# A change to a kernel

A Trainium2 kernel in Tile. Each change is traced through the code before it is run; then its result is given, and at the end why.

## The inputs

From the reference program:

~~~python
kernel_name = 'mk_conv_seq_d4_conv_nchw192_85d34d'
~~~

The reference program's inputs, by name, type and shape:

~~~text
x: float32 [4, 192, 56, 56]
L0_conv_bn_gamma: float32 [192]
L0_conv_bn_beta: float32 [192]
L0_conv_qkv_w: float32 [576, 192]
L0_conv_qkv_b: float32 [576]
L0_conv_dm_w: float32 [49, 64, 7, 7]
L0_conv_dm_b: float32 [49]
L0_conv_rel_bias: float32 [49, 6]
L0_conv_proj_w: float32 [192, 192]
L0_conv_proj_b: float32 [192]
L0_conv_c1_w: float32 [768, 192]
L0_conv_c1_b: float32 [768]
L0_conv_c2_w: float32 [192, 768]
L0_conv_c2_b: float32 [192]
L1_conv_wg1: float32 [32, 192]
L1_conv_bn2_g: float32 [32]
L1_conv_bn2_b: float32 [32]
L1_conv_bn2_m: float32 [32]
L1_conv_bn2_v: float32 [32]
L1_conv_wg2: float32 [32, 32]
L1_conv_bg2: float32 [32]
L1_conv_beta: float32 [1]
L1_conv_w1d: float32 [192, 192, 3]
L1_conv_b1d: float32 [192]
L1_conv_bn1_g: float32 [192]
L1_conv_bn1_b: float32 [192]
L1_conv_bn1_m: float32 [192]
L1_conv_bn1_v: float32 [192]
L2_conv_n1g: float32 [192]
L2_conv_n1b: float32 [192]
L2_conv_qkv_w: float32 [576, 192]
L2_conv_qkv_b: float32 [576]
L2_conv_temp: float32 [6, 1, 1]
L2_conv_rpb: float32 [225, 6]
L2_conv_proj_w: float32 [192, 192]
L2_conv_proj_b: float32 [192]
L2_conv_hft_w: float32 [192, 1, 3, 3]
L2_conv_hft_b: float32 [192]
L2_conv_n2g: float32 [192]
L2_conv_n2b: float32 [192]
L2_conv_fc1_w: float32 [768, 192]
L2_conv_fc1_b: float32 [768]
L2_conv_sgn_g: float32 [384]
L2_conv_sgn_b: float32 [384]
L2_conv_sg_w: float32 [384, 1, 3, 3]
L2_conv_sg_b: float32 [384]
L2_conv_fc2_w: float32 [192, 384]
L2_conv_fc2_b: float32 [192]
L3_conv_ln_w: float32 [192]
L3_conv_ln_b: float32 [192]
L3_conv_in_proj_w: float32 [384, 192]
L3_conv_conv_w: float32 [192, 1, 3, 3]
L3_conv_conv_b: float32 [192]
L3_conv_x_proj_w: float32 [4, 20, 192]
L3_conv_dt_proj_w: float32 [4, 192, 12]
L3_conv_dt_proj_b: float32 [4, 192]
L3_conv_A_log: float32 [4, 192, 4]
L3_conv_Ds: float32 [4, 192]
L3_conv_out_norm_w: float32 [192]
L3_conv_out_norm_b: float32 [192]
L3_conv_out_proj_w: float32 [192, 192]
~~~

## The kernel

This version passes the check below. Parts that the changes do not touch are left out, as marked.

~~~python
from contextlib import ExitStack
import numpy as np
import concourse.bacc as bacc
import concourse.bass as bass
import concourse.tile as tile
from concourse import mybir
from concourse.bass_utils import run_bass_kernel_spmd
from concourse.masks import make_identity
F32 = mybir.dt.float32
AF = mybir.ActivationFunctionType
ALU = mybir.AluOpType
AX = mybir.AxisListType
PSUM = bass.MemoryType.PSUM
DRAM = bass.MemoryType.DRAM
B, C, H, W = 4, 192, 56, 56
HW = H * W
HALF = 96
CH = 448
NCHUNK = HW // CH
EPS = 1e-5
HEADS, HD, WIN = 6, 32, 7
# ... lines 22 to 26 left out
WS, STRIDE, PADW = 8, 6, 62
NS, DTR, SCH = 4, 12, 784
NSC = HW // SCH
class Pack:
    def __init__(self, p):
        self.p, self.parts, self.at, self.n = p, [], {}, 0
# ... lines 33 to 37 left out
        self.at[name] = (self.n, a.shape)
# ... lines 39 to 64 left out
def pack_layer01(i):
# ... lines 66 to 88 left out
    conv = np.zeros((2, 64, 4, WIN, 2, K49), np.float32)
# ... lines 90 to 114 left out
def pack_layer2(i):
# ... lines 116 to 132 left out
    bias = g("rpb")[idx]
    p128.add("bias", np.tile(bias.transpose(0, 2, 1), (2, 1, 1)))
# ... lines 135 to 147 left out
    for at in (0, 32):
# ... lines 149 to 161 left out
    tiles = {}
# ... lines 163 to 168 left out
def pixels(ap):
    return ap.rearrange("(h p) n -> p h n", p=HALF)
def bcast(ap, axis, n):
    a = ap.unsqueeze(axis)
    shape = list(a.shape)
    shape[axis] = n
    return a.to_broadcast(shape)
def rows2(ap, w=W):
    return ap.rearrange("p (y x) -> p y x", x=w)
class Norm:
    def __init__(self, nc, pool, parts, groups):
# ... lines 180 to 182 left out
        self.eps = pool.tile([parts, 1], F32, name=f"eps_{parts}_{groups}")
        nc.vector.memset(self.eps, EPS)
    def __call__(self, work, psum, tag, src, out):
# ... lines 186 to 189 left out
        mean = psum.tile([P, CH], F32, name="ln_mean", tag=tag)
# ... lines 191 to 195 left out
        sq = work.tile([P, G, CH], F32, name="ln_sq", tag="ln_sq")
        nc.scalar.activation(sq, xc, AF.Square)
        var = psum.tile([P, CH], F32, name="ln_var", tag=tag)
        for k in range(G):
            nc.tensor.matmul(var, self.ones, sq[:, k], start=(k == 0), stop=(k == G - 1))
        rstd = work.tile([P, CH], F32, name="ln_rstd", tag="ln_rstd")
        nc.scalar.activation(rstd, var, AF.Sqrt, bias=self.eps)
        nc.vector.reciprocal(rstd, rstd)
        for k in range(G):
            nc.vector.tensor_mul(out[:, k], like(xc[:, k]), like(rstd))
def dwconv3(nc, dst, pad, w, b):
    for t in range(9):
        src = pad[:, t // 3 : t // 3 + H, t % 3 : t % 3 + W]
        if t == 0:
            nc.vector.tensor_scalar(dst, src, w[:, 0:1], b, ALU.mult, ALU.add)
        else:
            nc.vector.scalar_tensor_tensor(dst, src, w[:, t : t + 1], dst, ALU.mult, ALU.add)
def zero_border(nc, pad):
    n = H + 2
    nc.gpsimd.memset(pad[:, 0:1, :], 0.0)
    nc.gpsimd.memset(pad[:, n - 1 : n, :], 0.0)
    nc.gpsimd.memset(pad[:, 1 : n - 1, 0:1], 0.0)
    nc.gpsimd.memset(pad[:, 1 : n - 1, n - 1 : n], 0.0)
def layers01(tc, x_in, packs, aps, dst):
    nc = tc.nc
    with ExitStack() as ctx:
        const = ctx.enter_context(tc.tile_pool(name="a_const", bufs=1))
        dram = ctx.enter_context(tc.tile_pool(name="a_dram", bufs=1, space=DRAM))
# ... lines 224 to 228 left out
        with tc.tile_pool(name="a_stat", bufs=2) as sp:
            stats = sp.tile([HALF, 2, B * NCHUNK, nc.vector.BN_STATS_DIM], F32, name="stats", bufs=1)
            for b in range(B):
                xs = sp.tile([HALF, 2, HW], F32, name="xs")
                nc.sync.dma_start(xs, pixels(x_in[b]))
                for h in range(2):
                    for c in range(NCHUNK):
                        nc.vector.bn_stats(stats[:, h, b * NCHUNK + c, :], xs[:, h, c * CH : (c + 1) * CH])
# ... lines 237 to 255 left out
        with tc.tile_pool(name="a_ps0", bufs=1, space=PSUM) as ps0, tc.tile_pool(name="a_sb0", bufs=1) as sb0:
# ... lines 257 to 270 left out
            nc.vector.tensor_copy(bnr, bcast(bn_c, 2, 112))
# ... lines 272 to 298 left out
        with tc.tile_pool(name="a_zero", bufs=1) as zp:
# ... lines 300 to 304 left out
        xp = ctx.enter_context(tc.tile_pool(name="a_x", bufs=2))
        p1 = ctx.enter_context(tc.tile_pool(name="a_1", bufs=1))
        p2 = ctx.enter_context(tc.tile_pool(name="a_2", bufs=2))
        ps_conv = ctx.enter_context(tc.tile_pool(name="a_psc", bufs=2, space=PSUM))
        ps_t = ctx.enter_context(tc.tile_pool(name="a_pst", bufs=2, space=PSUM))
        ps_mm = ctx.enter_context(tc.tile_pool(name="a_psm", bufs=2, space=PSUM))
        ps_acc = ctx.enter_context(tc.tile_pool(name="a_psa", bufs=2, space=PSUM))
# ... lines 312 to 314 left out
        def begin(b):
            x = xp.tile([HALF, 2, HW], F32, name="x")
            nc.sync.dma_start(x, pixels(x_in[b]))
            xr = x.rearrange("p h (a y x) -> p h a y x", a=2, x=W)
            for c in range(7):
                xpc = p2.tile([HALF, 2, 4, 2, W], F32, name="xpc", tag="xpc")
                for h in range(2):
                    nc.scalar.copy(xpc[:, h].rearrange("p i a x -> p a i x"), xr[:, h, :, 4 * c : 4 * c + 4, :])
                vt = p2.tile([112, NG, 4, 64], F32, name="vt", tag="vt")
                for j in range(2):
                    pv = ps_mm.tile([112, 2, C], F32, name="pv", tag="mm")
                    for i in range(2):
                        for h in range(2):
                            nc.tensor.matmul(
                                pv[:, i],
                                xpc[:, h, 2 * j + i].rearrange("p a x -> p (a x)"),
                                w["a96.wv"][:, h],
                                start=(h == 0),
                                stop=(h == 1),
                            )
                    nc.vector.tensor_add(
                        vt[:, :, 2 * j : 2 * j + 2, :].rearrange("p g i c -> p i g c"),
                        pv.rearrange("p i (g c) -> p i g c", c=64),
                        bcast(v_bias, 1, 2).rearrange("p i (g c) -> p i g c", c=64),
                    )
                for a in range(2):
                    y0 = 3 + 28 * a + 4 * c
                    nc.sync.dma_start(
                        vmem[b % 2][:, 3 : 3 + W, y0 : y0 + 4, :].rearrange("g x y c -> x g (y c)"),
                        vt[56 * a : 56 * a + 56].rearrange("p g i c -> p g (i c)"),
                    )
            return x
        def logits(x, hd, attn, rsum, slot):
            q = qk_in[hd % 2]
            xr = x.rearrange("p h (i r x) -> p h i r x", r=2, x=W)
            for c in range(4):
                pq = ps_mm.tile([128, 7, W], F32, name="pqk", tag="mm")
# ... lines 352 to 360 left out
                for r in range(2):
                    i0 = 7 * c + 2 - r
                    s = slice(64 * r, 64 * r + 64)
                    nc.scalar.activation(
                        q[s, i0 : i0 + 7, 3 : 3 + W],
                        pq[s],
                        AF.Identity,
                        bias=qk_bias[s, hd : hd + 1],
                        scale=qk_scale[s],
                    )
            s98 = p2.tile([98, 14, 2, W], F32, name="s98", tag="s98")
            for c in range(4):
                pc = ps_conv.tile([98, 7, W], F32, name="pc")
                for m in range(4):
                    for dx in range(WIN):
                        t = m * WIN + dx
                        nc.tensor.matmul(
                            pc,
                            w["a128.conv"][:, t, :],
# ... lines 380 to 383 left out
                y0 = 7 * (c % 2)
                nc.scalar.activation(
                    s98[:, y0 : y0 + 7, c // 2, :], pc, AF.Identity, bias=rel_bias[:, hd : hd + 1]
                )
            for y0, n in ((0, 5), (5, 5), (10, 4)):
                pt = ps_t.tile([112, 5, 98], F32, name="pt")
                for i in range(n):
                    nc.tensor.transpose(
                        pt[:, i, :], s98[:, y0 + i].rearrange("p a x -> p (a x)"), ident[:98, :98]
                    )
                v = pt[:, :n, :].rearrange("p i (r k) -> p (i r) k", k=K49)
                mx = p2.tile([112, 10], F32, name="mx", tag="mx")
                nc.vector.tensor_reduce(mx[:, : 2 * n], v, AX.X, ALU.max)
                nc.vector.tensor_sub(attn[:, slot, 2 * y0 : 2 * (y0 + n), :], v, bcast(mx[:, : 2 * n], 2, K49))
            nc.scalar.activation(attn[:, slot], attn[:, slot], AF.Exp)
            nc.vector.tensor_reduce(rsum[:, slot], attn[:, slot], AX.X, ALU.add)
            nc.vector.reciprocal(rsum[:, slot], rsum[:, slot])
        def aggregate(b, g, attn, o, dxs):
            og = o[:, :, 64 * g : 64 * g + 64].rearrange("p y (h c) -> p y h c", c=HD)
            for dx in dxs:
# ... lines 404 to 409 left out
                for dy in range(WIN):
                    k = dy * WIN + dx
                    vv = v[:, dy : dy + 28, :].rearrange("p y (h c) -> p y h c", c=HD)
                    wt = bcast(attn[:, :, :, k].rearrange("p h y -> p y h"), 3, HD)
# ... lines 414 to 419 left out
        def normalize(g, rsum, o):
            og = o[:, :, 64 * g : 64 * g + 64].rearrange("p y (h c) -> p y h c", c=HD)
            nc.vector.tensor_mul(og, og, bcast(rsum.rearrange("p h y -> p y h"), 3, HD))
        def mlp(x, o):
            xr = x.rearrange("p h (a n) -> p h a n", a=2)
            for c in range(7):
                px = slice(4 * c * W, 4 * (c + 1) * W)
                ot = p2.tile([HALF, 2, 2, 4, W], F32, name="ot", tag="xpc")
                for h in range(2):
                    pt = ps_mm.tile([HALF, 4, 2, W], F32, name="pot", tag="mm")
                    for i in range(4):
                        nc.tensor.transpose(
                            pt[:, i].rearrange("p a x -> p (a x)"),
# ... lines 433 to 435 left out
                    nc.scalar.copy(ot[:, h].rearrange("p a i x -> p i a x"), pt)
                for h in range(2):
                    pp = ps_mm.tile([HALF, 2, CH // 2], F32, name="pp", tag="mm")
                    for k in range(2):
                        nc.tensor.matmul(
                            pp,
# ... lines 442 to 446 left out
                    nc.vector.scalar_tensor_tensor(
                        xr[:, h, :, px], pp, w["a96.proj_b"][:, h : h + 1], xr[:, h, :, px], ALU.add, ALU.add
                    )
                acc = [ps_acc.tile([HALF, 2, CH // 2], F32, name="pacc", tag="acc") for _ in range(2)]
                for m in range(6):
                    ph = ps_mm.tile([128, 2, CH // 2], F32, name="ph", tag="mm")
                    for k in range(2):
                        nc.tensor.matmul(
                            ph,
                            w["a96.c1T"][:, k, 128 * m : 128 * m + 128],
                            xr[:, k, :, px],
# ... lines 458 to 460 left out
                    hm = p2.tile([128, 2, CH // 2], F32, name="hm", tag="hm")
                    nc.scalar.activation(hm, ph, AF.Gelu, bias=w["a128.c1_b"][:, m : m + 1])
# ... lines 463 to 470 left out
                for h in range(2):
                    nc.vector.scalar_tensor_tensor(
                        xr[:, h, :, px], acc[h], w["a96.c2_b"][:, h : h + 1], xr[:, h, :, px], ALU.add, ALU.add
                    )
        def filters(x):
            gs = p1.tile([32, NCHUNK], F32, name="gs")
            for c in range(NCHUNK):
                pg = ps_mm.tile([32, CH], F32, name="pg", tag="mm")
                for h in range(2):
                    nc.tensor.matmul(
                        pg, w["a96.wg1T"][:, h], x[:, h, c * CH : (c + 1) * CH], start=(h == 0), stop=(h == 1)
                    )
                junk = p2.tile([32, CH], F32, name="junk", tag="hm")
                nc.scalar.activation(junk, pg, AF.Relu, bias=t2, scale=s2, accum_out=gs[:, c : c + 1])
# ... lines 485 to 487 left out
            px = ps_mm.tile([32, 1], F32, name="pxg", tag="mm")
            nc.tensor.matmul(px, w["a32.wg2T"], xg, start=True, stop=True)
            xt = p1.tile([32, 1], F32, name="xt")
            nc.scalar.activation(xt, px, AF.Tanh, bias=w["a32.bg2"])
# ... lines 492 to 494 left out
            psum_s = ps_mm.tile([32, 1], F32, name="pxs", tag="mm")
# ... lines 496 to 503 left out
            plo = ps_mm.tile([HALF, 32], F32, name="plo", tag="mm")
# ... lines 505 to 507 left out
            phi = ps_mm.tile([HALF, 32], F32, name="phi", tag="mm")
# ... lines 509 to 511 left out
            for h in range(2):
# ... lines 513 to 518 left out
                mm = p1.tile([HALF, 1], F32, name="m_max", tag="m_max")
                nc.vector.tensor_reduce(mm, mr, AX.X, ALU.max)
                nc.vector.scalar_tensor_tensor(m, mr, mm, m, ALU.is_equal, ALU.mult)
                pt = ps_mm.tile([32, HALF], F32, name="p_oh", tag="mm")
                nc.tensor.transpose(pt, m, ident[:HALF, :HALF])
                mt = p1.tile([32, HALF], F32, name="m_t", tag="m_t")
                nc.vector.tensor_copy(mt, pt)
                pf = ps_mm.tile([HALF, DCT * DCT], F32, name="p_f", tag="mm")
                nc.tensor.matmul(pf, mt, w["a32.basis"], start=True, stop=True)
                nc.vector.tensor_copy(filt[:, h], pf)
        def gate(b, x):
            yv = p1.tile([HALF, 2], F32, name="yv")
            for h in range(2):
                r1 = p1.tile([HALF, H * DCT], F32, name="pool_x")
                nc.vector.tensor_reduce(r1, x[:, h].rearrange("p (n i) -> p n i", i=H // DCT), AX.X, ALU.add)
                r2 = p1.tile([HALF, DCT * DCT], F32, name="pool_y")
                nc.vector.tensor_reduce(
                    r2.rearrange("p (a b) -> p a b", b=DCT),
                    r1.rearrange("p (a i b) -> p a b i", i=H // DCT, b=DCT),
# ... lines 538 to 544 left out
            py = ps_mm.tile([HALF, 2], F32, name="py", tag="mm")
# ... lines 546 to 557 left out
            for h in range(2):
                nc.scalar.activation(x[:, h], x[:, h], AF.Copy, scale=sc[:, h : h + 1])
            nc.sync.dma_start(pixels(dst[b]), x)
        units = [(b, g) for b in range(B) for g in range(NG)]
        xs, tiles = {}, {}
        def prepare(u, slot):
            b, g = units[u]
            if slot == 0:
                if g == 0:
                    xs[b] = begin(b)
# ... lines 568 to 575 left out
        for u, (b, g) in enumerate(units):
            if g == 0:
                o = p1.tile([112, 28, C], F32, name="o", tag="o")
            attn, rsum = tiles.pop(u)
# ... lines 580 to 586 left out
            if g == NG - 1:
                x = xs.pop(b)
# ... lines 589 to 592 left out
def strided(ap, step, n):
    return bass.AP(ap.tensor, ap.offset, [list(ap.ap[0]), [step, n]] + [list(d) for d in ap.ap[1:]])
def layer2(tc, src, packs, aps, dst):
    nc = tc.nc
    with ExitStack() as ctx:
        const = ctx.enter_context(tc.tile_pool(name="b_const", bufs=1))
# ... lines 599 to 605 left out
        with tc.tile_pool(name="b_ps0", bufs=1, space=PSUM) as ps0:
# ... lines 607 to 631 left out
        pp = ctx.enter_context(tc.tile_pool(name="b_p", bufs=1))
        for b in range(B):
            p = pp.tile([HALF, 2, HW], F32, name="p", tag="p")
            with ExitStack() as stage:
                l2_attention(nc, tc, stage, w, ident, ones, norm, src[b], p)
            with ExitStack() as stage:
                l2_mlp(nc, tc, stage, w, norm, norm_z, src[b], p, dst[b])
def l2_attention(nc, tc, stage, w, ident, ones, norm, src, p):
    p1 = stage.enter_context(tc.tile_pool(name="b_a1", bufs=1))
    p2 = stage.enter_context(tc.tile_pool(name="b_a2", bufs=2))
    ps = stage.enter_context(tc.tile_pool(name="b_aps", bufs=3, space=PSUM))
    ps1 = stage.enter_context(tc.tile_pool(name="b_aps1", bufs=1, space=PSUM))
    xn = p1.tile([97, 2, PADW, PADW], F32, name="xn")
    for k in range(2):
        nc.gpsimd.memset(xn[:, k], 0.0)
    nc.gpsimd.memset(xn[HALF:97, 0, 3 : 3 + H, 3 : 3 + W], 1.0)
# ... lines 648 to 650 left out
    for c in range(NCHUNK):
        xl = p2.tile([HALF, 2, 8, W], F32, name="xl", tag="xl")
        nc.sync.dma_start(xl.rearrange("p h y x -> p h (y x)"), pixels(src)[:, :, c * CH : (c + 1) * CH])
        norm(p2, ps, "mm", xl, xn[:HALF, :, 3 + 8 * c : 11 + 8 * c, 3 : 3 + W])
    def project(quads):
        nq = len(quads)
        xw = p2.tile([97, 2, 2, 4, 64], F32, name="xw", tag="xw")
        at = 0
        while at < nq:
            wy, t = divmod(quads[at], 5)
            n = min(nq - at, 5 - t)
            for k in range(2):
                for g in range(2):
                    y, x = STRIDE * (wy + 5 * g), STRIDE * 2 * t
                    nc.gpsimd.tensor_copy(
                        xw[:, k, g, 2 * at : 2 * (at + n)].rearrange("p w (y x) -> p w y x", x=WS),
                        strided(xn[:, k, y : y + WS, x : x + WS], STRIDE, 2 * n),
                    )
            at += n
        q, kk = (p2.tile([HALF, 2, 2, 4, 64], F32, name=n, tag=n) for n in ("q", "k"))
        for h in range(2):
            for wn, t in (("wq", q), ("wk", kk)):
                pq = ps.tile([HALF, 2, 4, 64], F32, name="pq", tag="mm")
# ... lines 674 to 682 left out
                if wn == "wq":
                    nc.scalar.activation(
                        t[:, h, :, : 2 * nq], pq[:, :, : 2 * nq], AF.Copy, scale=w["b96.temp"][:, h : h + 1]
                    )
                else:
                    nc.scalar.copy(t[:, h, :, : 2 * nq], pq[:, :, : 2 * nq])
        v = p2.tile([128, 2, 2, C], F32, name="v", tag="v")
        for i in range(nq):
            pv = ps.tile([128, 2, C], F32, name="pv", tag="mm")
# ... lines 692 to 703 left out
    def softmax(nq, q, kk, h):
        s = ps1.tile([128, 3, 512], F32, name="s", tag="s")
        for hd in range(3):
            c = slice(32 * hd, 32 * hd + 32)
# ... lines 708 to 718 left out
        nc.vector.tensor_add(
            ev,
            s[:, :, : 128 * nq].rearrange("p h (i j) -> p h i j", j=64),
            bcast(w["b128.bias"][:, 3 * h : 3 * h + 3], 2, 2 * nq),
# ... lines 723 to 725 left out
        nc.vector.tensor_sub(ev, ev, bcast(mx[:, :, : 2 * nq], 3, 64))
        nc.scalar.activation(ev, ev, AF.Exp)
        return e
    def values(quads, v, e, h):
        nq = len(quads)
        et = p2.tile([128, 2, 3, 128], F32, name="et", tag="et")
        for i in range(nq):
            pt = ps.tile([128, 3, 128], F32, name="pt", tag="mm")
            for hd in range(3):
                nc.tensor.transpose(
                    pt[:, hd], e[:, hd, 2 * i : 2 * i + 2].rearrange("p w j -> p (w j)"), ident
                )
            nc.scalar.copy(et[:, i], pt)
        for wx in range(2):
            r = slice(64 * wx, 64 * wx + 64)
            os = ps1.tile([HALF, 2, 2, 2, 64], F32, name=f"os{wx}", tag=f"os{wx}")
            for hd in range(3):
                c = slice(32 * hd, 32 * hd + 32)
# ... lines 744 to 761 left out
    before = None
    for q0 in range(0, 25, 2):
        quads = list(range(q0, min(q0 + 2, 25)))
        q, kk, v = project(quads)
        for h in range(2):
            e = softmax(len(quads), q, kk, h)
            if before is not None:
# ... lines 769 to 771 left out
    for h in range(2):
        o, s = (acc[:, h, j, 3 : 3 + H, 3 : 3 + W] for j in range(2))
        nc.vector.reciprocal(s, s)
        nc.vector.tensor_mul(o, o, s)
    for c in range(NCHUNK):
        for h in range(2):
            po = ps.tile([HALF, 8, W], F32, name="po", tag="mm")
            for k in range(2):
                nc.tensor.matmul(
                    po,
# ... lines 782 to 786 left out
            nc.scalar.activation(
                rows2(p[:, h, c * CH : (c + 1) * CH]), po, AF.Identity, bias=w["b96.proj_b"][:, h : h + 1]
            )
def l2_mlp(nc, tc, stage, w, norm, norm_z, src, p, dst):
    p1 = stage.enter_context(tc.tile_pool(name="b_m1", bufs=1))
    p2 = stage.enter_context(tc.tile_pool(name="b_m2", bufs=2))
    ps = stage.enter_context(tc.tile_pool(name="b_mps", bufs=6, space=PSUM))
    F = W + 2
    def chunk(c):
        return slice(c * CH, (c + 1) * CH)
# ... lines 797 to 806 left out
    def add_up(t, u, n):
        m = n // 2
        uv = bcast(u.rearrange("p (y x) -> p y x", x=m), 3, 2)
        for r in range(2):
            v = t.rearrange("p (y r x s) -> p y r x s", r=2, x=m, s=2)[:, :, r]
            nc.vector.tensor_add(v, v, uv)
# ... lines 813 to 819 left out
    pad = p1.tile([HALF, 2, F, F], F32, name="pad", tag="pad")
    sv = s2.rearrange("p (h y x) -> p h y x", h=2, x=W // 2)
    for h in range(2):
        zero_border(nc, pad[:, h])
        pv = p[:, h].rearrange("p (y r x s) -> p y r x s", r=2, x=W // 2, s=2)
        for r in range(2):
            nc.vector.tensor_sub(
                pad[:, h, 1 + r : 1 + H : 2, 1 : 1 + W].rearrange("p y (x s) -> p y x s", s=2),
                pv[:, :, r],
                bcast(sv[:, h], 3, 2),
            )
    gate = p1.tile([HALF, 2, HW], F32, name="gate", tag="big")
    for h in range(2):
        dwconv3(nc, rows2(gate[:, h]), pad[:, h], w["b96.hft_w"][:, h], w["b96.hft_b"][:, h : h + 1])
        nc.scalar.activation(gate[:, h], gate[:, h], AF.Sigmoid)
        nc.vector.tensor_mul(p[:, h], p[:, h], gate[:, h])
    xn = p1.tile([HALF, 2, HW], F32, name="xn2", tag="pad")
    for c in range(NCHUNK):
        xl = p2.tile([HALF, 2, CH], F32, name="xl2", tag="xl2")
        nc.sync.dma_start(xl, pixels(src)[:, :, chunk(c)])
        nc.gpsimd.tensor_add(p[:, :, chunk(c)], p[:, :, chunk(c)], xl)
        norm(p2, ps, "mm", p[:, :, chunk(c)], xn[:, :, chunk(c)])
    def fc1(m, c):
        pz = ps.tile([128, CH], F32, name="pz", tag="mm")
        for k in range(2):
            nc.tensor.matmul(
                pz,
                w["b96.fc1T"][:, k, 128 * m : 128 * m + 128],
                xn[:, k, chunk(c)],
# ... lines 849 to 851 left out
        return pz
# ... lines 853 to 855 left out
    for c in range(NCHUNK):
        for m in range(3):
            nc.scalar.activation(
                z2[:, m, 1 + 8 * c : 9 + 8 * c, 1 : 1 + W],
                rows2(fc1(3 + m, c)),
                AF.Gelu,
                bias=w["b128.fc1_b"][:, 3 + m : 4 + m],
            )
    for c in range(NCHUNK):
        zc = z2[:, :, 1 + 8 * c : 9 + 8 * c, 1 : 1 + W]
        norm_z(p2, ps, "mm", zc, zc)
        for m in range(3):
            nc.scalar.activation(
                zc[:, m],
                zc[:, m],
                AF.Identity,
                bias=w["b128.sgn_b"][:, m : m + 1],
                scale=w["b128.sgn_g"][:, m : m + 1],
            )
    g = p1.tile([128, 3, HW], F32, name="g", tag="big")
    for m in range(3):
        dwconv3(nc, rows2(g[:, m]), z2[:, m], w["b128.sg_w"][:, m], w["b128.sg_b"][:, m : m + 1])
    for c in range(NCHUNK):
        z1 = p2.tile([128, 3, CH], F32, name="z1", tag="ln_xc")
        for m in range(3):
            nc.scalar.activation(z1[:, m], fc1(m, c), AF.Gelu, bias=w["b128.fc1_b"][:, m : m + 1])
        nc.gpsimd.tensor_mul(z1, z1, g[:, :, chunk(c)])
        out = p2.tile([HALF, 2, CH], F32, name="out2", tag="xl2")
        for h in range(2):
            po = ps.tile([HALF, CH], F32, name="po2", tag="mm")
            for m in range(3):
                nc.tensor.matmul(
                    po, w["b128.fc2T"][:, m, HALF * h : HALF * h + HALF], z1[:, m], start=(m == 0), stop=(m == 2)
                )
            nc.vector.scalar_tensor_tensor(
                out[:, h], po, w["b96.fc2_b"][:, h : h + 1], p[:, h, chunk(c)], ALU.add, ALU.add
            )
        nc.sync.dma_start(pixels(dst)[:, :, chunk(c)], out)
def layer3(tc, src, packs, aps, dst):
    nc = tc.nc
    with ExitStack() as ctx:
        const = ctx.enter_context(tc.tile_pool(name="c_const", bufs=1))
        dram = ctx.enter_context(tc.tile_pool(name="c_dram", bufs=1, space=DRAM))
        w = load_packs(nc, const, packs, aps)
        inT = w["c96.inT"]
        in_b = const.tile([HALF, 4], F32, name="in_b")
        with tc.tile_pool(name="c_ps0", bufs=1, space=PSUM) as ps0:
            pb = ps0.tile([HALF, 4], F32, name="pb")
            for m in range(4):
                for k in range(2):
                    nc.tensor.matmul(
                        pb[:, m : m + 1],
                        inT[:, k, HALF * m : HALF * m + HALF],
                        w["c96.ln_b"][:, k : k + 1],
                        start=(k == 0),
                        stop=(k == 1),
                    )
            nc.vector.tensor_copy(in_b, pb)
        for k in range(2):
            nc.vector.tensor_scalar_mul(inT[:, k], inT[:, k], w["c96.ln_w"][:, k : k + 1])
        a_neg = const.tile([128, 4, 6], F32, name="a_neg")
        nc.scalar.activation(a_neg, w["c128.A_log"], AF.Exp)
        nc.vector.tensor_scalar_mul(a_neg, a_neg, -1.0)
        d_sum = const.tile([HALF, 2], F32, name="d_sum")
        nc.vector.tensor_reduce(d_sum, w["c96.Ds"], AX.X, ALU.add)
        ones = const.tile([HALF, HALF], F32, name="c_ones")
        nc.vector.memset(ones, 1.0 / C)
        eps = const.tile([HALF, 1], F32, name="c_eps")
        nc.vector.memset(eps, EPS)
        ident = const.tile([HALF, HALF], F32, name="c_ident")
        make_identity(nc, ident)
        diag = const.tile([HALF, 2, 9, HALF], F32, name="diag")
        for h in range(2):
            for t in range(9):
# ... lines 930 to 941 stand in the diff
        last = per.tile([128, 2, 6], F32, name="last")
        prods = [[dram.tile([40, HW], F32, name=f"prod{b}_{o}") for o in range(2)] for b in range(B)]
# ... lines 944 to 1071 stand in the diff
            for s in range(2)
            for o in range(2)
            for c in (range(NSC) if s == 0 else reversed(range(NSC)))
        ]
        loaded, sized = {}, {}
        def load(t):
            b, o, s, c = steps[t]
            px = slice(c * SCH, (c + 1) * SCH)
            m = prods[b][o]
            dr = p2.tile([64, SCH], F32, name="dr", tag="dr")
            for h in range(2):
                nc.sync.dma_start(dr[32 * h : 32 * h + DTR], m[20 * s : 20 * s + DTR, px])
            bc = []
            for i in range(2):
                r = 20 * s + DTR + NS * i
                v = p2.tile([128, SCH], F32, name=f"bc{i}", tag=f"bc{i}")
                nc.sync.dma_start(v, bcast(m[r : r + NS, px], 1, 32))
                bc.append(v)
            loaded[t] = (dr, *bc)
        def sizes(t):
            b, o, s, c = steps[t]
            px = slice(c * SCH, (c + 1) * SCH)
            dr, b_, c_ = loaded.pop(t)
            dts, dus = [], []
            k = o + 2 * s
            for h in range(2):
                dts.append(p2.tile([HALF, SCH], F32, name=f"dt{h}", tag=f"dt{h}"))
                dus.append(p2.tile([HALF, SCH], F32, name=f"du{h}", tag=f"du{h}"))
            for a in range(2):
                cols = slice(a * SC2, (a + 1) * SC2)
                pds = [ps.tile([HALF, SC2], F32, name="pd", tag="mm") for h in range(2)]
                for h in range(2):
                    nc.tensor.matmul(
                        pds[h],
                        w["c128.dtw"][32 * h : 32 * h + DTR, k, HALF * h : HALF * h + HALF],
                        dr[32 * h : 32 * h + DTR, cols],
                        start=True,
                        stop=True,
                    )
                for h in range(2):
                    nc.scalar.activation(dts[h][:, cols], pds[h], AF.Softplus, bias=w["c96.dt_b"][:, h, k : k + 1])
            exp_set()
            sized[t] = (dts, dus, b_, c_)
            def mul(h):
                u = us[b % 2]
                if o == 0:
                    nc.vector.tensor_mul(dus[h], dts[h], u[:, h, px])
                else:
                    uv = u[:, h].rearrange("p (y x) -> p x y", x=W)[:, px.start // H : px.stop // H]
                    nc.vector.tensor_mul(rows2(dus[h], H), rows2(dts[h], H), uv)
            return mul
        groups = [(t, h, j) for t in range(len(steps)) for h in range(2) for j in range(3)]
        reps = {}
        def rep(tiles, key, pool, tag):
            t, h, j = key
            r = slice(32 * j, 32 * j + 32)
            pr = pool.tile([128, 1024], F32, name=tag, tag=tag)
            for lo, hi in ((0, 512), (512, SCH)):
                yield nc.tensor.matmul(
                    pr[:, lo:hi], w["c96.rep"][r], tiles[h][r, lo:hi], start=True, stop=True
                )
            reps[tag, key] = pr[:, :SCH]
        def repeat(i):
            parts = []
            if i >= 0:
                parts.append(rep(sized[groups[i][0]][1], groups[i], ps_u, "rep_u"))
            if i + AHEAD < len(groups):
                key = groups[i + AHEAD]
                parts.append(rep(sized[key[0]][0], key, ps_d, "rep_d"))
            for _ in range(3):
                for p in parts:
                    next(p, None)
            if i + AHEAD < len(groups):
                t, h, j = key
                b, o, s, c = steps[t]
                da = p2.tile([128, SCH], F32, name="da", tag="da", bufs=AHEAD + 1)
                g = 3 * h + j
                k = o + 2 * s
                nc.scalar.activation(da, reps.pop(("rep_d", key)), AF.Exp, scale=a_neg[:, k, g : g + 1])
                reps["da", key] = da
        def add_y(t, h, hs):
            b, o, s, c = steps[t]
            px = slice(c * SCH, (c + 1) * SCH)
            u = us[b % 2]
            for a in range(2):
                py = ps.tile([HALF, SC2], F32, name="py", tag="mm")
                cols = slice(a * SC2, (a + 1) * SC2)
                for j in range(3):
                    nc.tensor.matmul(
                        py[32 * j : 32 * j + 32], w["c128.sum"], hs[j][:, cols], start=True, stop=True
                    )
                pa = slice(px.start + a * SC2, px.start + (a + 1) * SC2)
                if o == 0 and s == 0:
                    nc.vector.scalar_tensor_tensor(
                        y[:, h, pa], u[:, h, pa], d_sum[:, h : h + 1], py, ALU.mult, ALU.add
                    )
                elif o == 0:
                    nc.vector.tensor_add(y[:, h, pa], y[:, h, pa], py)
                else:
                    yv = y[:, h].rearrange("p (y x) -> p x y", x=W)[:, pa.start // H : pa.stop // H]
                    nc.vector.tensor_add(yv, yv, rows2(py, H))
        def run(gen, n=None):
            while n is None or n > 0:
                if next(gen, gen) is gen:
                    return
                if n is not None:
# ... lines 1178 to 1184 stand in the diff
                mul(h)
# ... lines 1186 to 1199 stand in the diff
                    load(t + 1)
                if (h, j) == (0, 2) and t + 1 < len(steps):
                    mul = sizes(t + 1)
                dts, dus, b_, c_ = sized[t]
                repeat(i)
# ... lines 1205 to 1212 stand in the diff
                head = c == (NSC - 1 if s else 0)
                nc.vector.tensor_tensor_scan(st[:, r], da[:, r], st[:, r], 0.0 if head else l0, ALU.mult, ALU.add)
                nc.gpsimd.tensor_copy(l1, st[:, 0:1] if s else st[:, SCH - 1 : SCH])
                nc.gpsimd.tensor_mul(st, st, c_)
                hs.append(st)
                if j == 2:
                    waiting.append((i + 2, t, h, hs))
                    hs = []
                while waiting and waiting[0][0] <= i:
                    add_y(*waiting.pop(0)[1:])
# ... lines 1223 to 1238 stand in the diff
        return nc.dram_tensor(name, shape, F32, kind="ExternalInput").ap()
    x = dram_in("x", [B, C, HW])
    aps = [{n: dram_in(n, [p.p, p.n]) for n, p in layer.items()} for layer in packs]
    aps[0].update({n: dram_in(n, list(a.shape)) for n, a in extra.items()})
    out = nc.dram_tensor("out", [B, C, HW], F32, kind="ExternalOutput").ap()
    with tile.TileContext(nc) as tc:
        with tc.tile_pool(name="between", bufs=1, space=DRAM) as dram:
            x1 = [dram.tile([C, HW], F32, name=f"x1_{b}") for b in range(B)]
            x2 = [dram.tile([C, HW], F32, name=f"x2_{b}") for b in range(B)]
            layers01(tc, [x[b] for b in range(B)], packs[0], aps[0], x1)
            layer2(tc, x1, packs[1], aps[1], x2)
            layer3(tc, x2, packs[2], aps[2], [out[b] for b in range(B)])
    return nc
def kernel(**inputs):
    x = np.asarray(inputs["x"])
    layer01, extra = pack_layer01(inputs)
    packs = [layer01, pack_layer2(inputs), pack_layer3(inputs)]
    arrays = {"x": np.ascontiguousarray(x.reshape(B, C, HW)), **extra}
    for layer in packs:
        arrays.update({n: p.array() for n, p in layer.items()})
    nc = build(packs, extra)
    res = run_bass_kernel_spmd(nc, [arrays], core_ids=[0])
    return np.asarray(res.results[0]["out"]).reshape(B, C, H, W)
~~~

## The check

Each version is built for the chip and then run in the instruction-level simulator with its race detector on. The run must end, and the outputs must be finite and agree with the reference within bounds. A version can fail by a data race, a semaphore race, a deadlock, NaN or inf, wrong values, a read of memory that it has not written, or a refusal by the build. The simulator fills memory that was never written with NaN and refuses most reads of bytes that still belong to an earlier tile. Tile gives a tile its slot at its first write; tiles of one tag take their slots in the order in which the code first writes them, while other ready work may be reordered; a deadlock over slots is found when the kernel is built.

## Change 1, to the kernel above

~~~diff
--- before.py
+++ after.py
@@ -930,12 +930,11 @@
                 nc.vector.tensor_scalar_mul(diag[:, h, t], ident, w["c96.conv_w"][:, h, t : t + 1])
         per = ctx.enter_context(tc.tile_pool(name="c_per", bufs=1))
         p2 = ctx.enter_context(tc.tile_pool(name="c_2", bufs=2))
-        ps = ctx.enter_context(tc.tile_pool(name="c_ps", bufs=4, space=PSUM))
+        ps = ctx.enter_context(tc.tile_pool(name="c_ps", bufs=3, space=PSUM))
+        ps_c = ctx.enter_context(tc.tile_pool(name="c_psc", bufs=1, space=PSUM))
         ps_u = ctx.enter_context(tc.tile_pool(name="c_psu", bufs=1, space=PSUM))
         ps_d = ctx.enter_context(tc.tile_pool(name="c_psd", bufs=1, space=PSUM))
         SC2 = SCH // 2
-        R7 = 7
-        CP = R7 * W
         AHEAD = 2
         us = [per.tile([HALF, 2, HW], F32, name=f"u{i}") for i in range(2)]
         y = per.tile([HALF, 2, HW], F32, name="y")
@@ -944,128 +943,146 @@
         zmem = [dram.tile([C, HW], F32, name=f"zmem{b}") for b in range(B)]
         def exp_set():
             nc.scalar.preload_act_table_set("natural_log_exp_and_others")
-        def layer_norm(x, out, n):
-            mean = ps.tile([HALF, 512], F32, name="ln_mean", tag="mm")[:, :n]
+        def layer_norm(x, out):
+            mean = ps.tile([HALF, CH], F32, name="ln_mean", tag="mm")
             for k in range(2):
                 nc.tensor.matmul(mean, ones, x[:, k], start=(k == 0), stop=(k == 1))
             nc.vector.tensor_sub(out, x, bcast(mean, 1, 2))
-            sq = p2.tile([HALF, 2, 504], F32, name="ln_sq", tag="sq", bufs=1)[:, :, :n]
+            sq = p2.tile([HALF, 2, CH], F32, name="ln_sq", tag="sq")
             nc.scalar.activation(sq, out, AF.Square)
             yield
-            var = ps.tile([HALF, 512], F32, name="ln_var", tag="mm")[:, :n]
+            var = ps.tile([HALF, CH], F32, name="ln_var", tag="mm")
             for k in range(2):
                 nc.tensor.matmul(var, ones, sq[:, k], start=(k == 0), stop=(k == 1))
-            rstd = p2.tile([HALF, 504], F32, name="ln_rstd", tag="rstd", bufs=1)[:, :n]
-            nc.scalar.activation(rstd, var, AF.Ln, bias=eps)
-            nc.scalar.activation(rstd, rstd, AF.Exp, scale=-0.5)
-            nc.vector.tensor_mul(out, out, bcast(rstd, 1, 2))
-        def begin(b):
+            nc.scalar.activation(var, var, AF.Ln, bias=eps)
+            nc.scalar.activation(var, var, AF.Exp, scale=-0.5)
+            nc.vector.tensor_mul(out, out, bcast(var, 1, 2))
+            yield
+        pads = {}
+        def begin(b, c):
             u = us[b % 2]
-            for c in range(H // R7):
-                y0, y1 = max(R7 * c - 1, 0), min(R7 * c + R7 + 1, H)
-                n = (y1 - y0) * W
-                at = y0 - (R7 * c - 1)
-                xl = p2.tile([HALF, 2, 504], F32, name="xl", tag="xl")[:, :, :n]
-                nc.sync.dma_start(xl, pixels(src[b])[:, :, y0 * W : y1 * W])
-                pad = p2.tile([HALF, 2, R7 + 2, W + 2], F32, name="pad3", tag="pad", bufs=1)
-                nc.gpsimd.memset(pad[:, :, :, 0 : W + 2 : W + 1], 0.0)
-                if c == 0:
-                    nc.gpsimd.memset(pad[:, :, 0], 0.0)
-                if y1 == H:
-                    nc.gpsimd.memset(pad[:, :, R7 + 1], 0.0)
+            xl = p2.tile([HALF, 2, CH], F32, name="xl", tag="xl")
+            nc.sync.dma_start(xl, pixels(src[b])[:, :, c * CH : (c + 1) * CH])
+            pad = p2.tile([HALF, 2, 11, W + 2], F32, name="pad3", tag="pad")
+            pads[b, c] = pad
+            nc.gpsimd.memset(pad[:, :, :, 0 : W + 2 : W + 1], 0.0)
+            if c == 0:
+                nc.gpsimd.memset(pad[:, :, 1], 0.0)
+            if c == NCHUNK - 1:
+                nc.gpsimd.memset(pad[:, :, 10], 0.0)
+            yield
+            xn = p2.tile([HALF, 2, CH], F32, name="xn3", tag="xn")
+            yield from layer_norm(xl, xn)
+            for m in range(2):
+                px = ps.tile([HALF, CH], F32, name="px", tag="mm")
+                for k in range(2):
+                    nc.tensor.matmul(
+                        px, inT[:, k, HALF * m : HALF * m + HALF], xn[:, k], start=(k == 0), stop=(k == 1)
+                    )
+                nc.scalar.activation(
+                    pad[:, m, 2:10, 1 : 1 + W], rows2(px), AF.Identity, bias=in_b[:, m : m + 1]
+                )
                 yield
-                xn = p2.tile([HALF, 2, 504], F32, name="xn3", tag="xn")[:, :, :n]
-                yield from layer_norm(xl, xn, n)
+            if c > 0:
+                nc.gpsimd.tensor_copy(pad[:, :, 0:2, 1 : 1 + W], pads.pop((b, c - 1))[:, :, 8:10, 1 : 1 + W])
+            y0, y1 = max(8 * c - 1, 0), 8 * c + (8 if c == NCHUNK - 1 else 7)
+            n = y1 - y0
+            at = y0 - (8 * c - 1)
+            px = slice(y0 * W, y1 * W)
+            zt = p2.tile([HALF, 2, CH], F32, name="zt", tag="zt", bufs=1)
+            for h in range(2):
+                pz = ps.tile([HALF, CH], F32, name="pz3", tag="mm")
+                for k in range(2):
+                    nc.tensor.matmul(
+                        pz,
+                        inT[:, k, HALF * (2 + h) : HALF * (3 + h)],
+                        xn[:, k],
+                        start=(k == 0),
+                        stop=(k == 1),
+                    )
+                nc.scalar.activation(zt[:, h], pz, AF.Identity, bias=in_b[:, 2 + h : 3 + h])
                 yield
-                for m in range(2):
-                    px = ps.tile([HALF, 512], F32, name="px", tag="mm")[:, :n]
-                    for k in range(2):
-                        nc.tensor.matmul(
-                            px, inT[:, k, HALF * m : HALF * m + HALF], xn[:, k], start=(k == 0), stop=(k == 1)
-                        )
-                    nc.scalar.activation(
-                        pad[:, m, at : at + y1 - y0, 1 : 1 + W], rows2(px), AF.Identity, bias=in_b[:, m : m + 1]
-                    )
+            for h in range(2):
+                pc = ps_c.tile([HALF, 512], F32, name="pconv", tag="conv")[:, : n * W]
+                for t in range(9):
+                    nc.tensor.matmul(
+                        rows2(pc),
+                        diag[:, h, t],
+                        pad[:, h, at + t // 3 : at + t // 3 + n, t % 3 : t % 3 + W],
+                        start=(t == 0),
+                        stop=(t == 8),
+                    )
+                    if t % 3 == 2 and t < 8:
+                        yield
+                nc.scalar.activation(u[:, h, px], pc, AF.Identity, bias=w["c96.conv_b"][:, h : h + 1])
                 yield
-                zo = (R7 * c - y0) * W
-                zt = p2.tile([HALF, 2, CP], F32, name="zt", tag="zt", bufs=1)
-                pc = []
-                for h in range(2):
-                    px = ps.tile([HALF, CP], F32, name="px", tag="mm")
-                    for k in range(2):
-                        nc.tensor.matmul(
-                            px,
-                            inT[:, k, HALF * (2 + h) : HALF * (3 + h)],
-                            xn[:, k, zo : zo + CP],
-                            start=(k == 0),
-                            stop=(k == 1),
-                        )
-                    nc.scalar.activation(zt[:, h], px, AF.Silu, bias=in_b[:, 2 + h : 3 + h])
-                for h in range(2):
-                    px = ps.tile([HALF, R7, W], F32, name="pconv", tag="mm")
-                    for t in range(9):
-                        nc.tensor.matmul(
-                            px,
-                            diag[:, h, t],
-                            pad[:, h, t // 3 : t // 3 + R7, t % 3 : t % 3 + W],
-                            start=(t == 0),
-                            stop=(t == 8),
-                        )
-                    nc.scalar.activation(
-                        rows2(u[:, h, c * CP : (c + 1) * CP]), px, AF.Silu, bias=w["c96.conv_b"][:, h : h + 1]
-                    )
-                exp_set()
-                nc.sync.dma_start(pixels(zmem[b])[:, :, c * CP : (c + 1) * CP], zt)
+            nc.scalar.activation(u[:, :, px], u[:, :, px], AF.Silu)
+            nc.scalar.activation(zt, zt, AF.Silu)
+            exp_set()
+            yield
+            nc.sync.dma_start(pixels(zmem[b])[:, :, c * CH : (c + 1) * CH], zt)
+            yield from product(b, 0, px, u[:, :, px])
+        def begin_columns(b, c):
+            uv = us[b % 2].rearrange("p h (y x) -> p h x y", x=W)[:, :, 8 * c : 8 * c + 8]
+            yield from product(b, 1, slice(c * CH, (c + 1) * CH), uv)
+        def product(b, o, px, u):
+            n = px.stop - px.start
+            pp = ps.tile([40, 512], F32, name="pxp", tag="mm")[:, :n]
+            for k in range(2):
+                nc.tensor.matmul(pp, w["c96.xpT"][:, k, o], u[:, k], start=(k == 0), stop=(k == 1))
+            t = p2.tile([40, 512], F32, name="pt", tag="pt")[:, :n]
+            nc.scalar.copy(t, pp)
+            yield
+            nc.sync.dma_start(prods[b][o][:, px], t)
+        def final(b, c):
+            px = slice(c * CH, (c + 1) * CH)
+            xl = p2.tile([HALF, 2, CH], F32, name="xl3", tag="xl")
+            nc.sync.dma_start(xl, pixels(src[b])[:, :, px])
+            sz = p2.tile([HALF, 2, CH], F32, name="sz", tag="sz", bufs=1)
+            nc.sync.dma_start(sz, pixels(zmem[b])[:, :, px])
+            yn = p2.tile([HALF, 2, CH], F32, name="yn", tag="xn")
+            yield from layer_norm(y[:, :, px], yn)
+            for h in range(2):
+                nc.scalar.activation(
+                    yn[:, h],
+                    yn[:, h],
+                    AF.Identity,
+                    bias=w["c96.out_norm_b"][:, h : h + 1],
+                    scale=w["c96.out_norm_w"][:, h : h + 1],
+                )
+            nc.gpsimd.tensor_mul(yn, yn, sz)
+            yield
+            for h in range(2):
+                po = ps.tile([HALF, CH], F32, name="po", tag="mm")
+                for k in range(2):
+                    nc.tensor.matmul(
+                        po,
+                        w["c96.outT"][:, k, HALF * h : HALF * h + HALF],
+                        yn[:, k],
+                        start=(k == 0),
+                        stop=(k == 1),
+                    )
+                nc.vector.tensor_add(xl[:, h], xl[:, h], po)
                 yield
-                product(b, 0, c)
-                yield
-            for c in range(W // R7):
-                product(b, 1, c)
-                yield
-        def product(b, o, c):
-            u = us[b % 2]
-            px = ps.tile([40, CP], F32, name="pxp", tag="mm")
-            for k in range(2):
-                if o == 0:
-                    v = u[:, k, c * CP : (c + 1) * CP]
-                else:
-                    v = u[:, k].rearrange("p (y x) -> p x y", x=W)[:, c * R7 : (c + 1) * R7]
-                nc.tensor.matmul(px, w["c96.xpT"][:, k, o], v, start=(k == 0), stop=(k == 1))
-            t = p2.tile([40, CP], F32, name="pt", tag="pt")
-            nc.scalar.copy(t, px)
-            nc.sync.dma_start(prods[b][o][:, c * CP : (c + 1) * CP], t)
-        def final(b):
-            for c in range(H // R7):
-                px = slice(c * CP, (c + 1) * CP)
-                xl = p2.tile([HALF, 2, 504], F32, name="xl3", tag="xl")[:, :, :CP]
-                nc.sync.dma_start(xl, pixels(src[b])[:, :, px])
-                sz = p2.tile([HALF, 2, CP], F32, name="sz", tag="sz", bufs=1)
-                nc.sync.dma_start(sz, pixels(zmem[b])[:, :, px])
-                yn = p2.tile([HALF, 2, 504], F32, name="yn", tag="xn")[:, :, :CP]
-                yield from layer_norm(y[:, :, px], yn, CP)
-                for h in range(2):
-                    nc.scalar.activation(
-                        yn[:, h],
-                        yn[:, h],
-                        AF.Identity,
-                        bias=w["c96.out_norm_b"][:, h : h + 1],
-                        scale=w["c96.out_norm_w"][:, h : h + 1],
-                    )
-                yield
-                nc.vector.tensor_mul(yn, yn, sz)
-                for h in range(2):
-                    po = ps.tile([HALF, CP], F32, name="po", tag="mm")
-                    for k in range(2):
-                        nc.tensor.matmul(
-                            po,
-                            w["c96.outT"][:, k, HALF * h : HALF * h + HALF],
-                            yn[:, k],
-                            start=(k == 0),
-                            stop=(k == 1),
-                        )
-                    nc.vector.tensor_add(xl[:, h], xl[:, h], po)
-                nc.sync.dma_start(pixels(dst[b])[:, :, px], xl)
-                yield
+            nc.sync.dma_start(pixels(dst[b])[:, :, px], xl)
+        def chain(gens, depth):
+            gens = list(gens)
+            active = []
+            while gens or active:
+                while gens and len(active) < depth:
+                    active.append(gens.pop(0))
+                    if len(active) > 1:
+                        break
+                for g in list(active):
+                    if next(g, g) is g:
+                        active.remove(g)
+                    else:
+                        yield
+        def begin_all(b, depth):
+            yield from chain((begin(b, c) for c in range(NCHUNK)), depth)
+            yield from chain((begin_columns(b, c) for c in range(NCHUNK)), depth)
+        def final_all(b, depth):
+            yield from chain((final(b, c) for c in range(NCHUNK)), depth)
         steps = [
             (b, o, s, c)
             for b in range(B)
@@ -1178,7 +1195,7 @@
                     n -= 1
         with tc.manual_schedule(engines={mybir.EngineType.PE, mybir.EngineType.Activation, mybir.EngineType.DVE, mybir.EngineType.Pool}):
             exp_set()
-            run(begin(0))
+            run(begin_all(0, 2))
             load(0)
             mul = sizes(0)
             for h in range(2):
@@ -1186,14 +1203,13 @@
             load(1)
             for i in range(-AHEAD, 0):
                 repeat(i)
-            ahead, behind, hs, waiting = iter(()), iter(()), [], []
+            ahead, behind, hs, waiting, quota = iter(()), iter(()), [], [], 0.0
             for i, key in enumerate(groups):
                 t, h, j = key
                 b, o, s, c = steps[t]
-                first = 6 * 4 * NSC * b
-                at = i - first
+                at = i - 6 * 4 * NSC * b
                 if at == 0:
-                    ahead = begin(b + 1) if b + 1 < B else iter(())
+                    ahead = begin_all(b + 1, 1) if b + 1 < B else iter(())
                 if (h, j) == (0, 0) and 0 < t < len(steps) - 1:
                     if steps[t + 1][0] != b:
                         run(ahead)
@@ -1205,8 +1221,7 @@
                 da = reps.pop(("da", key))
                 g = 3 * h + j
                 st = p2.tile([128, SCH], F32, name="st", tag="st", bufs=6)
-                ru = reps.pop(("rep_u", key))
-                nc.vector.tensor_mul(st, ru, b_)
+                nc.vector.tensor_mul(st, reps.pop(("rep_u", key)), b_)
                 r = slice(None, None, -1 if s else 1)
                 l0 = last[:, t % 2, g : g + 1]
                 l1 = last[:, (t + 1) % 2, g : g + 1]
@@ -1223,16 +1238,22 @@
                 if t + 1 < len(steps) and h == 1 and j < 2:
                     mul(j)
                 if at == 1 and b > 0:
-                    behind = final(b - 1)
-                if at > 0:
-                    run(behind, 3 if at < 4 else 1)
-                if at > 12:
-                    run(ahead, 1)
+                    behind = final_all(b - 1, 1)
+                if 0 < at < 4:
+                    run(behind, 4)
+                elif 4 <= at < 16:
+                    run(behind, 2)
+                else:
+                    run(behind)
+                    quota += 1.45
+                    while quota >= 1:
+                        run(ahead, 1)
+                        quota -= 1
                 if h == 1 and j == 2:
                     del sized[t]
             while waiting:
                 add_y(*waiting.pop(0)[1:])
-            run(final(B - 1))
+            run(final_all(B - 1, 3))
 def build(packs, extra):
     nc = bacc.Bacc("TRN2", target_bir_lowering=False, num_devices=1)
     def dram_in(name, shape):
~~~

### Trace

1. The hunks, in the diff's order.
 - Pools: `ps` goes from 4 to 3 bufs, and `ps_c` appears with 1 buf. `R7` and `CP` go.
 - `layer_norm`: CH wide, `sq` has 2 bufs, `rstd` is replaced by in-place work on PSUM `var`, and a last `yield` is added.
 - `begin(b, c)`: one generator per chunk of 8 rows. Tags include `xl`, `pad` (2), `xn` (2), `zt` (1) and PSUM `conv` (1). `pads` carries the previous chunk's pad.
 - `begin_columns`, `product` and `final(b, c)`: per chunk, with tags that include `pt`, `xn`, `xl` and `sz` (1).
 - `chain`, `begin_all`, `final_all`: interleave the generators.
 - Main: `run(begin_all(0, 2))`, depth 1 inside the loop, new quotas, `run(final_all(B - 1, 3))`. `ru` is inlined.

2. PSUM space. `ps` holds 3 banks (448 or 512 fp32 each fits 2 KiB), and `ps_c` holds 1. `rep_u` and `rep_d` are 1024 fp32, so 2 banks each. 3 + 1 + 2 + 2 = 8 banks, which is exactly what the Trainium skill's PSUM page gives. The space closes.

3. Operands. `nc.scalar.activation(var, var, AF.Ln, ...)` reads and writes PSUM in fp32, a 4-byte dtype, and ScalarE may do both. `tensor_mul(out, out, bcast(var, 1, 2))` has one PSUM input, the allowed number. `nc.gpsimd.tensor_mul(yn, yn, sz)` and the pad copy touch SBUF only. Closed.

4. Geometry of the conv rows. Pad row 2 holds image row 8c, and rows 0:2 hold rows 8c-2 and 8c-1.
 - For c = 0: y0 = 0, y1 = 7, at = 1, and taps read pad rows 1 to 9. Row 1 is memset, rows 2 to 9 are written.
 - For c = 3: y0 = 23, y1 = 31, n = 8, at = 0, and rows 0 to 9 are read. Rows 0 and 1 come from the previous pad's rows 8:10.
 - For c = 6: y0 = 47, y1 = 56, n = 9, at = 0, and rows 0 to 10 are read. Row 10 is memset. 9 * 56 = 504 columns fit 512.

 The side columns 0 and 57 come from the memset with step `W + 1`. Coverage is 7 + 8*5 + 9 = 56 rows. Values close.

5. How `chain` starts generators at depth 2. `active` is empty, so `gens.pop(0)` appends chunk 0. Its length is 1, `len(active) > 1` is false, and the inner loop tests 1 < 2 again. Chunk 1 is appended, the length is 2, and the break follows. Both therefore enter in the same round, with no stagger. Each round advances chunk 0 by one segment and then chunk 1 by one segment.

6. Segments of `begin`: pad memsets (yield 1), mean and square (2), var and scale (3), px m = 0 (4), px m = 1 (5), zt h = 0 (6), zt h = 1 (7), then three per conv half (8 to 13), Silu (14), product (15). The count does not depend on c, so the pair stays in lockstep and ends in the same round.

7. Question: can two lockstep chunks share `zt`, made with `bufs=1`? In segment 6 chunk 0 issues `nc.scalar.activation(zt[:, h], pz, ...)` for h = 0, which takes the only slot. In the same round chunk 1 issues the same line on its own `zt` tile. That first write must wait for the release of chunk 0's tile. The remaining accessors of chunk 0's tile are the h = 1 activation (segment 7), `nc.scalar.activation(zt, zt, AF.Silu)` (segment 14) and the DMA to `zmem` (segment 15). The first two are on ScalarE and stand later in program order.

8. Could the scheduler move them ahead? The block is `with tc.manual_schedule(engines={... PE, ... Activation, ... DVE, ... Pool})`, so by its name and engine list these four queues keep the order of the code. The Trainium skill states that ScalarE's queue is strict FIFO. Chunk 1's zt write waits for a slot that only instructions behind it on ScalarE can free. That is a cycle, and it arises for b = 0, chunks 0 and 1, on every schedule.

9. The same test on `pc`, in `ps_c` with one buf. In segment 8 chunk 0 issues taps 0 to 2 of h = 0 and yields. Chunk 1 then issues its own tap 0, the first write of its `conv` tile. Chunk 0's taps 3 to 8 stand later on TensorE, and its draining activation follows them. TensorE keeps matmuls in program order, by the skill's TensorE page. This is a second cycle of the same kind.

10. The same test on `pad` with two slots. Chunks 2 and 3 start together. Chunk 3's memset in segment 1 needs the slot of chunk 1's pad, whose last reader is `nc.gpsimd.tensor_copy(... pads.pop((b, c - 1)) ...)` of chunk 2, in segment 6 on Pool, after that memset. This is a third cycle. Depth 1 has no such trouble: chunk c copies from c-1 before c+1 begins.

11. `xn` with two bufs at depth 2: chunk 2's xn comes after chunks 0 and 1 have ended, so it closes. PSUM `mm` tiles in the pair are drained inside their own segments, two halves in turn on three banks, so they close too. In `final_all(B - 1, 3)` the third chunk joins in round 2. Its `yn` subtraction on DVE then stands before chunk 0's scaling of its `yn`, with two slots of tag `xn`. The same pattern appears again.

12. The single-chunk calls inside the main loop: `run(ahead)` before `steps[t + 1][0] != b` still finishes the next image before its load. By 16 the calls `run(behind, 4)` and `run(behind, 2)` have drained `final_all`. u and y keep their usual tile dependencies. Nothing there comes earlier than step 7.

13. Weighing. Arithmetic, PSUM space and operand rules hold. The cycle over the single `zt` slot in the opening `run(begin_all(0, 2))` is certain in fixed engine order and is met before any output, with the `conv` bank and the pad slots behind it. The forecast is a slot deadlock, found when the kernel is built.

Verdict before the run: it deadlocks (chance of passing: 4 in 100).

### Result

The version deadlocked.

~~~text
DeadlockException: Deadlock detected!
Tile xl_23263 (needed by I-23264, InstDMACopy from kernel.py::965) is waiting for a slot of tag 'xl' (without tag= or offset=, a tile's tag is its name) of pool 'c_2' (bufs=2); all of that tag's slots are held by xl_23129, xl_23133.
Tile pad3_23131 (needed by I-23132, InstMemset from kernel.py::968) is waiting for a slot of tag 'pad' of pool 'c_2' (bufs=2); all of that tag's slots are held by pad3_22997, pad3_23002.
Tile zt_23052 (needed by I-23056, InstActivation from kernel.py::1003) is waiting for a slot of tag 'zt' (without tag= or offset=, a tile's tag is its name) of pool 'c_2' (bufs=1); all of that tag's slots are held by zt_23046.
Tile pconv_23069 (needed by I-23070, InstMatmult from kernel.py::1008) is waiting for a slot of tag 'conv' of pool 'c_psc' (bufs=1); all of that tag's slots are held by pconv_23065.
If the tiles on a line above must be live at the same time, raise bufs= for their tag or give some of them another tag.
  line 1280, in kernel: nc = build(packs, extra)
  line 1265, in build: with tile.TileContext(nc) as tc:
~~~

## Trying a fix

Steps 7, 9 and 10 found it: the second begin waits for zt_23046 (bufs=1), pconv_23065 (bufs=1) and both pad3 slots; waiting xl_23263 is the next pair's. Step 11's depth-3 yn cycle needs mending too. Starts in chain must be spaced nine rounds apart.

~~~diff
--- before.py
+++ after.py
@@ -1066,12 +1066,12 @@
                 yield
             nc.sync.dma_start(pixels(dst[b])[:, :, px], xl)
-        def chain(gens, depth):
+        def chain(gens, depth, gap=1):
             gens = list(gens)
-            active = []
+            active, age = [], 0
             while gens or active:
-                while gens and len(active) < depth:
+                if gens and len(active) < depth and (not active or age >= gap):
                     active.append(gens.pop(0))
-                    if len(active) > 1:
-                        break
+                    age = 0
+                age += 1
                 for g in list(active):
                     if next(g, g) is g:
@@ -1080,5 +1080,5 @@
                         yield
         def begin_all(b, depth):
-            yield from chain((begin(b, c) for c in range(NCHUNK)), depth)
+            yield from chain((begin(b, c) for c in range(NCHUNK)), depth, 9)
             yield from chain((begin_columns(b, c) for c in range(NCHUNK)), depth)
         def final_all(b, depth):
@@ -1254,5 +1254,5 @@
             while waiting:
                 add_y(*waiting.pop(0)[1:])
-            run(final_all(B - 1, 3))
+            run(final_all(B - 1, 2))
 def build(packs, extra):
     nc = bacc.Bacc("TRN2", target_bir_lowering=False, num_devices=1)
~~~

With gap 9 a chunk's segment 6 follows its predecessor's segment 15, which issues the zmem DMA. Segment 8 then finds conv drained, and segment 1 finds the pad copy of segment 6 already issued. Two final chunks fit the two xn slots; depth 1 keeps its segment counts. No buffer grows. A fault hidden behind the deadlock, such as a race or wrong values, remains possible, but the recount makes a pass likely. Chance of passing: 85 in 100.

The patched version passed the check.

The patched version passed; it was not run on a chip. The pass confirms the patch as a whole; no run tested a hunk alone. It cures the fault and gives up some overlap: nine of about sixteen segments, and two closing chunks at a time, not three. "both pad3 slots" is not the second begin's wait: by the numbering, `pad3_23131` is chunk 2's. "the next pair's" is wrong too: `xl_23263` is chunk 4's. "must" overstates nine: Silu is in segment 14 and the DMA is off the ordered engines.

## Why change 1 failed

The rule comes from the code and the message: in a manually ordered stream, a first write cannot get a slot whose release needs an instruction that stands behind it in that stream, or behind something in another ordered stream that waits for it.

Before the change, the loop in `begin(b)` issued all of one chunk's `zt`, conv and pad accesses before the next chunk's first writes, so one buffer sufficed for `zt` and for `pad`; conv took its bank from the four of `mm`.

On a chip. The build stops while the instructions are being ordered, so no program exists and nothing reaches a chip.

The trace in hindsight. The forecast was right. Step 7 decided it, resting on the segment count of step 6 and on step 8, which took the meaning of `manual_schedule` from its name and engine list; the message bears it out.

The result settles the `zt` cycle and the `conv` cycle of step 9. Step 10's cycle needs chunk 3's pad, while the printed wait is for chunk 2's, with chunks 0 and 1 holding both slots, so it was not reached. Step 11's cycle in `final_all(B - 1, 3)` was not shown by the message. By the code it closes on ScalarE, where chunk 2's `AF.Square`, which waits for the subtraction on DVE, stands before chunk 0's scaling.

The patched version is free of both: at gap 9 chunk c has made its pad copy before chunk c+1 starts, and the closing call has two chunks active for two `xn` slots.

To carry over. When generators that share pool tags are interleaved under a fixed engine order, number the segments and check, for each tag, that with all slots taken at least one of the tiles holding them has no accessor that stands, or needs an instruction that stands, on an ordered engine behind the next tile's first write or behind an instruction that waits for that write. An accessor that merely comes later in the code can be safe: in the patched closing call chunk 1's `sz` load, on a queue outside the ordered engines, stands in the code before chunk 0's `tensor_mul`, which reads the only `sz` slot. Check the stagger and `bufs` together: under a fixed engine order a tag held over many segments can need a long lag or another slot.
